# A change to a kernel

A Trainium2 kernel in raw Bass. Each change is traced through the code before it is run; then its result is given, and at the end why.

## The inputs

The reference program's inputs, by name, type and shape:

~~~text
x: float32 [10000, 512]
src: int32 [2500]
dst: int32 [2500]
L0_gnn_W_self: float32 [3, 512, 512]
L0_gnn_W_neigh: float32 [3, 512, 512]
L0_gnn_b: float32 [3, 512]
L0_mix_Wq: float32 [512, 512]
L0_mix_bq: float32 [512]
L0_mix_Wk: float32 [512, 512]
L0_mix_bk: float32 [512]
L0_mix_Wv: float32 [512, 512]
L0_mix_bv: float32 [512]
L0_mix_Wp: float32 [512, 512]
L0_mix_bp: float32 [512]
L0_mix_gamma_q: float32 [1]
L0_mix_beta_q: float32 [1]
L0_mix_gamma_k: float32 [1]
L0_mix_beta_k: float32 [1]
L0_mix_qG1: float32 [64, 64]
L0_mix_qG2: float32 [64, 64]
L0_mix_kG1: float32 [64, 64]
L0_mix_kG2: float32 [64, 64]
L0_ffn_Wg: float32 [512, 8]
L0_ffn_W1: float32 [8, 512, 32]
L0_ffn_b1: float32 [8, 32]
L0_ffn_W2: float32 [8, 32, 512]
L0_ffn_b2: float32 [8, 512]
~~~

## The kernel

This version passes the check below. Parts that the changes do not touch are left out, as marked.

~~~python
from contextlib import ExitStack
import numpy as np
import concourse.bass as bass
from concourse import mybir
F32 = mybir.dt.float32
F32R = mybir.dt.float32r
I32 = mybir.dt.int32
U32 = mybir.dt.uint32
ACT = mybir.ActivationFunctionType
ALU = mybir.AluOpType
AX = mybir.AxisListType
P = 128
PT = 125
J = 4
GT = PT * J
PA = 112
D = 512
# ... lines 18 to 27 left out
def need(eng, sem, value):
    if isinstance(value, int) and value <= 0:
        return
    eng.wait_ge(sem, value)
def alone(eng, waited):
    eng.sem_inc(waited, 1)
def tile_steps(eng, body, first, end, groups, peeled=2):
# ... lines 35 to 54 left out
def load_pair(eng, tile, dram, g, j0, sem):
    for part, view in rows_of(dram, g, j0, j0 + 2):
        eng.dma_start(tile[part, j0:j0 + 2, :], view).then_inc(sem, 16)
# ... lines 58 to 60 left out
class Pass:
# ... lines 62 to 66 left out
        self.pool_waited, self.dve_waited, self.sp_waited = (self.sem(n) for n in ("pool_waited", "dve_waited", "sp_waited"))
# ... lines 68 to 72 left out
    def sb(self, name, shape, dt=F32):
        return self.ctx.enter_context(self.nc.sbuf_tensor(f"{self.name}_{name}", shape, dt))
    def ps(self, name, shape=(P, 512), dt=F32):
        return self.ctx.enter_context(self.nc.psum_tensor(f"{self.name}_{name}", list(shape), dt))
    def sem(self, name):
        self.sems.append(self.nc.alloc_semaphore(f"{self.name}_{name}"))
        return self.sems[-1]
# ... lines 80 to 89 left out
    def load(self, sp, first=0, end=None):
        for i, dram in list(enumerate(self.drams))[first:end]:
# ... lines 92 to 126 left out
def build_pass_a(nc, k, arg, N, E, acc):
    G = N // GT
    assert E // PT == G
    with Pass(nc, "a") as w:
# ... lines 131 to 144 left out
        phq, pout = w.sb("phq", [PT, J, D]), w.sb("pout", [PT, J, D])
        stat, mv = w.sb("stat", [PT, J, 6]), w.sb("mv", [PT, J, 2])
        var, rstd = w.sb("var", [PT, J]), w.sb("rstd", [PT, J])
        zb_raw, zb = w.sb("zb_raw", [P, 2, C]), w.sb("zb", [P, 2, C])
# ... lines 149 to 155 stand in the diff
        k_full, p1_full, sk_full, q_full, t_full = (w.sem(n) for n in ("k_full", "p1_full", "sk_full", "q_full", "t_full"))
# ... lines 157 to 161 left out
        gz_done, half_done, phi_done, ph_hi, ph_lo, kacc_done, acc_done, p1_done = (w.sem(n) for n in (
            "gz_done", "half_done", "phi_done", "ph_hi", "ph_lo", "kacc_done", "acc_done", "p1_done"))
        xn_out = w.sem("xn_out")
        p_out = [w.sem(f"p_out{i}") for i in range(2)]
# ... lines 166 to 193 left out
        def is_last(g):
            return isinstance(g, int) and g == G - 1
        block = w.block()
        @block.sync
        def _(sp):
# ... lines 199 to 206 left out
            for i, z in enumerate("kq"):
                for m in range(2):
                    for d in range(2):
                        sp.dma_start(g_raw[d * R:(d + 1) * R, i, m * P + d * R:m * P + (d + 1) * R],
                                     arg[f"L0_mix_{z}G{m + 1}"]).then_inc(g_in, 16)
# ... lines 212 to 219 stand in the diff
                sp.dma_start(k.bias[:, l, :], arg["L0_gnn_b"][l:l + 1, :].partition_broadcast(P)).then_inc(rows_in, 16)
            sp.dma_start(k.bp[:, :], arg["L0_mix_bp"].rearrange("(o n) -> o n", o=1).partition_broadcast(P)).then_inc(rows_in, 16)
            def body(g):
                sp.wait_ge(xn_done, J * (g + 1))
                alone(sp, w.sp_waited)
                if not is_last(g):
                    load_group(sp, x, arg["x"], g + 1, x_in)
                for i in range(2):
                    store_pair(sp, k.hs[0], xn, g, 2 * i, xn_out)
                for i in range(2):
                    sp.wait_ge(p1_done, J * g + 2 * i + 2)
                    alone(sp, w.sp_waited)
                    store_pair(sp, k.ps[0], pout, g, 2 * i, p_out[i])
                for i in range(2):
                    sp.wait_ge(phi_done, 2 * J * g + J + 2 * i + 2)
# ... lines 235 to 241 stand in the diff
                sp.wait_ge(p_out[i], 32 * G)
                sp.wait_ge(q_out[i], 32 * G)
# ... lines 244 to 250 stand in the diff
            def rstds(g):
                pool.wait_ge(aggr, J * (g + 1))
                alone(pool, w.pool_waited)
                pool.tensor_scalar(var[:, :], mv[:, :, 1], LN_EPS, None, ALU.add).then_inc(var_done, 1)
                pool.wait_ge(var_done, g + 1)
                pool.tensor_tensor(rstd[:, :], var[:, :], k.minus_half[0:PT, 0:J], ALU.pow).then_inc(rstd_done, 1)
            def body(g):
                for j in range(J):
                    pool.wait_ge(xn_done, J * g + j + 1)
                    need(pool, acc_done, J * (g - 1) + j + 1)
                    alone(pool, w.pool_waited)
                    pool.tensor_copy(xs[0][:, j, :], xn[:, j, :]).then_inc(xs_hi, 1)
                    pool.wait_ge(xs_hi, J * g + j + 1)
                    pool.tensor_tensor(xs[1][:, j, :], xn[:, j, :], xs[0][:, j, :].bitcast(F32), ALU.subtract).then_inc(xs_lo, 1)
                if not is_last(g):
                    rstds(g + 1)
                for j in range(J):
                    pool.wait_ge(phi_done, 2 * J * g + j + 1)
                    need(pool, acc_done, J * (g - 1) + j + 1)
                    alone(pool, w.pool_waited)
                    pool.tensor_copy(ph[0][:, j, :], phk[:, j % 2, :]).then_inc(ph_hi, 1)
                    pool.wait_ge(ph_hi, J * g + j + 1)
                    pool.tensor_tensor(ph[1][:, j, :], phk[:, j % 2, :], ph[0][:, j, :].bitcast(F32), ALU.subtract).then_inc(ph_lo, 1)
                    need(pool, kacc_done, J * g + j)
                    pool.tensor_tensor(k.kacc[:, :], k.kacc[:, :], phk[:, j % 2, :], ALU.add).then_inc(kacc_done, 1)
                pool.wait_ge(edge_ready, 4 * (g + 1))
                alone(pool, w.pool_waited)
                at = bass.IndirectOffsetOnAxis(ap=rank_i[:, :], axis=0)
                pool.indirect_dma_start(out=k.edges_sorted[:, :], out_offset=at, in_=k.edge[:, :], in_offset=None).then_inc(scattered, 16)
                pool.indirect_dma_start(out=k.dst_sorted[:, :], out_offset=at, in_=k.edge[:, 1:2], in_offset=None).then_inc(scattered, 16)
# ... lines 281 to 348 left out
        def _(act):
# ... lines 350 to 358 left out
            def sketch(g, q):
                def square(j):
# ... lines 361 to 369 left out
                    act.activation(out, half[:, j % 2, :], ACT.Square, scale=float(R) ** -0.5).then_inc(phi_done, 1)
                for j in range(J):
                    for b in range(2):
# ... lines 373 to 375 left out
                        act.activation(gz[:, b, :].rearrange("p (a r) -> p a r", a=2),
                                       ring[n][0:PT, :].rearrange("p (a m r) -> p a m r", a=2, m=2)[:, :, 0, :],
                                       ACT.Copy).then_inc(gz_done, 1)
# ... lines 379 to 381 left out
            def body(g):
                if isinstance(g, int) and g == 0:
                    wt.split_hi(act, WS)
                project(g, 0, k_full, k_hi)
                if isinstance(g, int) and g == 0:
# ... lines 387 to 397 stand in the diff
                    turn(g + 1)
                sketch(g, 1)
# ... lines 400 to 402 left out
            turn(0)
# ... lines 404 to 410 stand in the diff
                    if j:
                        dve.wait_ge(stats, J * g + j)
                        alone(dve, w.dve_waited)
                        dve.bn_aggr(mv[:, j - 1, :], stat[:, j - 1, :]).then_inc(aggr, 1)
# ... lines 415 to 420 stand in the diff
                need(dve, t_hi, J * g)
                for j in range(J):
                    dve.tensor_scalar(xn[:, j, :], x[:, j, :], mv[:, j, 0:1], rstd[:, j:j + 1], ALU.subtract, ALU.mult).then_inc(xn_done, 1)
            def turn(g):
                for j in range(J):
                    dve.wait_ge(t_hi, J * g + j + 1)
                    dve.tensor_tensor(xt[1][:, :, j * PT:(j + 1) * PT], ring[j][:, 0:GT].rearrange("p (c t) -> p c t", c=C),
                                      xt[0][:, :, j * PT:(j + 1) * PT].bitcast(F32), ALU.subtract).then_inc(t_done, 1)
            def project(g, i, hi_done, done):
                for m in range(C):
                    dve.wait_ge(hi_done, C * g + m + 1)
                    dve.scalar_tensor_tensor(zt[1][:, m, :], ring[m][:, 0:GT], zb[:, i, m:m + 1], zt[0][:, m, :].bitcast(F32),
                                             ALU.add, ALU.subtract).then_inc(done, 1)
# ... lines 434 to 444 left out
            def rank_edges(g):
                d, low, half_row = k.edge_dst[:, bass.ds(g, 1)], k.edge_low[:, bass.ds(g, 1)], E // 2
                done = 6 * g
                for i in range(4):
                    need(dve, counted, done + i)
                    dve.tensor_scalar(hit[:, :], k.drow[0:PT, (i % 2) * half_row:(i % 2 + 1) * half_row], (d, low)[i // 2], 0.0,
                                      ALU.is_lt, ALU.add, accum_out=count[:, i:i + 1]).then_inc(counted, 1)
# ... lines 452 to 456 left out
                dve.tensor_scalar(own, own, -0.5, None, ALU.add).then_inc(counted, 1)
                need(dve, scattered, 32 * g)
                dve.scalar_tensor_tensor(rank[:, :], count[:, 0:1], count[:, 1:2], count[:, 4:5], ALU.add, ALU.add).then_inc(edge_step, 1)
                dve.scalar_tensor_tensor(below[:, :], count[:, 2:3], -1.0, count[:, 3:4], ALU.add, ALU.add).then_inc(edge_step, 1)
                dve.tensor_copy(k.edge[:, 0:1], k.edge_src[:, bass.ds(g, 1)]).then_inc(edge_ready, 1)
                dve.tensor_copy(k.edge[:, 1:2], d).then_inc(edge_ready, 1)
                dve.wait_ge(edge_step, 2 * g + 2)
                dve.tensor_tensor(k.edge[:, 2:3], rank[:, :], below[:, :], ALU.subtract).then_inc(edge_ready, 1)
                dve.tensor_copy(rank_i[:, :], rank[:, :]).then_inc(edge_ready, 1)
            def body(g):
                if isinstance(g, int) and g == 0:
                    wt.split_lo(dve, WS)
                project(g, 0, k_hi, k_done)
                if isinstance(g, int) and g == 0:
# ... lines 471 to 478 stand in the diff
                    dve.wait_ge(edges_in, 48)
                    dve.tensor_copy(k.drow[0:PT, 0:E], k.drow[0:PT, 0:E].bitcast(I32)).then_inc(cast, 1)
                    dve.tensor_copy(k.edge_dst[:, :], k.edge_dst[:, :].bitcast(I32)).then_inc(cast, 1)
                    dve.tensor_copy(k.edge_src[:, :], k.edge_src[:, :].bitcast(I32)).then_inc(cast, 1)
                    dve.wait_ge(cast, 3)
                    dve.tensor_scalar(k.edge_low[:, :], k.edge_dst[:, :], -0.75, None, ALU.add).then_inc(cast, 1)
                    dve.wait_ge(cast, 4)
                rank_edges(g)
# ... lines 487 to 492 stand in the diff
                dve.tensor_scalar(zb[:, i, :], zb_raw[:, i, :], gam[:, 2 * i:2 * i + 1], gam[:, 2 * i + 1:2 * i + 2],
                                  ALU.mult, ALU.add).then_inc(zb_done, 2)
# ... lines 495 to 497 left out
def build_neighbours(nc, k, arg, l, N, E):
    T = E // PT
    PE1 = PT + 1
    with Pass(nc, f"z{l}") as w:
        ahead = Weights(w, [arg["L0_gnn_W_self"][l + 1]], kept=k.w_self) if l < 2 else None
        got, index = w.sb("got", [PT, J, D]), w.sb("index", [PT, J], I32)
# ... lines 504 to 509 left out
        pagg = [w.ps(f"pagg{i}") for i in range(2)]
        pz = [w.ps(f"pz{i}") for i in range(2)]
# ... lines 512 to 519 stand in the diff
            return not isinstance(n, int) or 0 <= n < T
        def steps(eng, body):
            tile_steps(eng, body, -J, T, T // J, 1)
        @block.sync
        def _(sp):
# ... lines 525 to 543 stand in the diff
                n, jn = s + 2, (j + 2) % J
# ... lines 545 to 549 left out
                if ok(n):
                    need(pool, split_lo, n - J + 1)
                    alone(pool, w.pool_waited)
                    pool.tensor_copy(index[:, j:j + 1], k.src[:, bass.ds(n, 1)]).then_inc(index_done, 1)
                    pool.wait_ge(index_done, n + 1)
# ... lines 555 to 569 stand in the diff
            def body(s, j):
                n, jn = s + 2, (j + 2) % J
                if ok(n):
                    act.wait_ge(gathered[jn], 16 * ((n - jn) // J + 1))
                    need(act, sum_full, n - 1)
                    act.activation(split[0][:, j % 2, :], got[:, jn, :], ACT.Copy).then_inc(split_hi, 1)
                if ahead and isinstance(s, int) and s >= T - C:
                    ahead.split_chunk_hi(act, s - (T - C))
                n, r = s + 1, slot2(j + 1)
                if ok(n):
# ... lines 580 to 585 stand in the diff
            def body(s, j):
                n, r = s + 1, slot2(j + 1)
                if ok(n):
                    pe.wait_ge(same_done, n + 1)
                    pe.wait_ge(split_lo, n + 1)
                    need(pe, agg_done, C * (n - 1))
                    for c in range(C):
                        for i in range(2):
                            mm = pe.matmul(pagg[r][:, c * PE1:(c + 1) * PE1], split[i][:, r, c * P:(c + 1) * P], same[:, r, :],
                                           start=(i == 0), stop=(i == 1))
                    mm.then_inc(sum_full, 1)
                r = j % 2
                if ok(s):
                    pe.wait_ge(agg_lo, s + 1)
                    need(pe, z_done, s - 1)
                    for c in range(C):
                        mm = three(pe, pz[r][0:PT, :], aggs[0][:, r, c, 0:PT], aggs[1][:, r, c, 0:PT], k.w_neigh[0][:, c, :], k.w_neigh[1][:, c, :],
                                   c == 0, c == C - 1)
                    mm.then_inc(z_full, 1)
            steps(pe, body)
        @block.vector
        def _(dve):
            def body(s, j):
                n, r = s + 1, slot2(j + 1)
                if ok(n):
# ... lines 611 to 614 left out
                    for c in range(C):
                        dve.scalar_tensor_tensor(agg[:, r, c, :], first_run[:, r, :], agg[:, 1 - r, c, PT:PE1], pagg[r][:, c * PE1:(c + 1) * PE1],
                                                 ALU.mult, ALU.add).then_inc(agg_done, 1)
                if ahead and isinstance(s, int) and s >= T - C:
                    ahead.split_chunk_lo(dve, s - (T - C))
                m, q = s + 2, j % 2
                if ok(m):
                    need(dve, agg_done, C * (m - 1))
                    need(dve, sum_full, m - 1)
                    dve.tensor_scalar(same[:, q, :], k.drow[0:PT, bass.ds(m * PT, PE1)], k.dst[:, bass.ds(m, 1)], None, ALU.is_equal).then_inc(same_done, 1)
                    dve.tensor_scalar(first_run[:, q, :], k.drow[:, bass.ds(m * PT, PE1)], k.drow[:, bass.ds(m * PT, 1)], None, ALU.is_equal).then_inc(first_done, 1)
# ... lines 626 to 635 stand in the diff
def build_layer(nc, k, arg, l, N, E):
    G = N // GT
    NT = G * J
# ... lines 639 to 647 stand in the diff
        pout = w.sb("pout", [PT, J, D])
# ... lines 649 to 659 stand in the diff
            return (n - j) // J
        def ok(n):
            return not isinstance(n, int) or 0 <= n < NT
        def steps(eng, body):
            tile_steps(eng, body, -SUM - 4, NT, G)
        @block.sync
        def _(sp):
# ... lines 667 to 681 stand in the diff
                    alone(sp, w.sp_waited)
                    store_pair(sp, k.ps[l], pout, group(s, j), j - 1, p_out[j // 2])
            for i in range(2):
                load_pair(sp, pin, k.ps[l - 1], 0, 2 * i, p_in[i])
            steps(sp, body)
            for i in range(2):
                sp.wait_ge(h_out[i], 32 * G)
# ... lines 689 to 704 stand in the diff
                    pool.wait_ge(ss_done, n + 1)
                    alone(pool, w.pool_waited)
# ... lines 707 to 716 stand in the diff
            def body(s, j):
# ... lines 718 to 728 stand in the diff
                m = s + 1
                if ok(m):
                    r = (j + 1) % 2
# ... lines 732 to 752 stand in the diff
                if ok(m):
                    r = (j + 1) % 2
# ... lines 755 to 766 stand in the diff
            def body(s, j):
                m = s + 1
                if ok(m):
                    r, jm = (j + 1) % 2, (j + 1) % J
                    pe.wait_ge(h_done, m + 1)
                    need(pe, t_lo, m - 1)
                    for c in range(C):
                        mm = pe.transpose(pt[r][:, c * PT:(c + 1) * PT], h[:, jm, c * P:(c + 1) * P], k.ident[0:PT, 0:PT])
                    mm.then_inc(t_full, 1)
                if ok(s):
                    r = j % 2
                    pe.wait_ge(t_lo, s + 1)
                    need(pe, p_done, s - 1)
                    for c in range(C):
                        mm = three(pe, pp[r][0:PT, :], ht[0][:, r, c, :], ht[1][:, r, c, :], k.w_self[0][:, c, :], k.w_self[1][:, c, :], c == 0, c == C - 1)
                    mm.then_inc(p_full, 1)
            steps(pe, body)
def build_attention_matrix(nc, k, arg, acc, m_hi, m_lo, N, E):
    T = E // PT
    with Pass(nc, "m") as w:
# ... lines 787 to 794 left out
        loaded, a_done, sum_full, sum_done, t_full, t_done, zeroed, kv_full, outer_done, kv_done, m_full, m_done, hi_done, lo_done = (w.sem(n) for n in (
# ... lines 796 to 799 left out
        after = w.sb("after", [PT, T])
        own, is_last, inner, shift, target, row = (w.sb(n, [PT, T]) for n in ("own", "is_last", "inner", "shift", "target", "row"))
        own_i = w.sb("own_i", [PT, T], I32)
        edges_in, row_in, own_done, edge_step, target_done = (w.sem(n) for n in ("edges_in", "row_in", "own_done", "edge_step", "target_done"))
# ... lines 804 to 847 left out
        def _(dve):
            dve.wait_ge(sum_full, 1)
            dve.tensor_copy(ksum[:, :], bank[0][:, :]).then_inc(sum_done, 1)
            dve.wait_ge(sum_done, 1)
            dve.tensor_copy(k.ksum[:, :], ksum[0:PT, :]).then_inc(sum_done, 1)
# ... lines 853 to 857 left out
            dve.tensor_copy(own[:, :], own_i[:, :]).then_inc(edge_step, 1)
            dve.tensor_copy(k.src[:, :], cols[:, :, 0]).then_inc(edge_step, 1)
# ... lines 860 to 873 stand in the diff
            dve.wait_ge(outer_done, C)
            dve.wait_ge(zeroed, 1)
            for c in range(C):
                dve.wait_ge(kv_full, c + 1)
                for b in range(2):
                    one = slice(b * R, (b + 1) * R)
                    dve.tensor_tensor(kv[one, c, one], bank[c][one, one], outer[one, c, one], ALU.add).then_inc(kv_done, 1)
            ahead.split_lo(dve, 0)
# ... lines 882 to 889 stand in the diff
    HC = FE // P
    S = 32
    FH = FE + P
    with Pass(nc, "d") as w:
# ... lines 894 to 898 left out
        one_raw, one = w.sb("one_raw", [2 * S, PT]), w.sb("one", [2 * S, PT], F32R)
# ... lines 900 to 906 stand in the diff
        den, den_eps, rden = w.sb("den", [PT, H]), w.sb("den_eps", [PT, H]), w.sb("rden", [PT, H])
# ... lines 908 to 924 left out
        b_ty, b_tq, b_mix, b_ts, b_w1, b_w2 = (w.ps(n) for n in ("b_ty", "b_tq", "b_mix", "b_ts", "b_w1", "b_w2"))
# ... lines 926 to 934 stand in the diff
        ty_full, ty_hi, ty_lo, hid_full, top_done, gap_done, index_found, tanh_done, gelu_done = (w.sem(n) for n in (
# ... lines 936 to 939 left out
        def group(n, j):
            return (n - j) // J
        def ok(n):
            return not isinstance(n, int) or 0 <= n < NT
        def steps(eng, body):
            tile_steps(eng, body, -6, NT + 4, G)
        @block.sync
        def _(sp):
# ... lines 948 to 960 left out
            def body(s, j):
                n, jn = s + 1, (j + 1) % J
                if ok(n) and jn % 2 == 1 and ok(n + J):
                    sp.wait_ge(xh_done, n + 1)
                    alone(sp, w.sp_waited)
                    load_pair(sp, xin, arg["x"], group(n, jn) + 1, jn - 1, x_in[jn // 2])
                n, jn = s + 2, (j + 2) % J
                if ok(n) and jn % 2 == 1 and ok(n + J):
                    sp.wait_ge(qn_done, n + 1)
                    alone(sp, w.sp_waited)
                    load_pair(sp, qin, k.phi_q, group(n, jn) + 1, jn - 1, q_in[jn // 2])
                    sp.wait_ge(h_done, n + 1)
                    alone(sp, w.sp_waited)
                    load_pair(sp, pin, k.ps[2], group(n, jn) + 1, jn - 1, p_in[jn // 2])
                n = s - 4
                if ok(n) and j % 2 == 1:
                    sp.wait_ge(res_done, n + 1)
                    alone(sp, w.sp_waited)
                    store_pair(sp, out, res, group(n, j), j - 1, o_out[j // 2])
            steps(sp, body)
            for i in range(2):
                sp.wait_ge(o_out[i], 32 * G)
        @block.gpsimd
        def _(pool):
# ... lines 985 to 990 left out
            pool.wait_ge(expert_set, 1)
# ... lines 992 to 1007 stand in the diff
                    pool.wait_ge(aggr, n + 1)
                    alone(pool, w.pool_waited)
                    pool.tensor_scalar(var[:, :], mv[:, r, 1:2], LN_EPS, None, ALU.add).then_inc(var_done, 1)
# ... lines 1011 to 1014 left out
                if ok(n):
                    pool.wait_ge(ss_done, n + 1)
                    alone(pool, w.pool_waited)
# ... lines 1018 to 1028 stand in the diff
                    pool.wait_ge(h_done, n + 1)
                    need(pool, x2_done, n - 1)
                    pool.tensor_tensor(xh[:, jn % 2, :], xin[:, jn, :], h[:, jn % 2, :], ALU.add).then_inc(xh_done, 1)
                n = s + 4
                if ok(n):
# ... lines 1034 to 1043 stand in the diff
            def body(s, j):
                n = s + 1
# ... lines 1046 to 1052 left out
                if ok(n):
                    if isinstance(s, int) and s == 4:
# ... lines 1055 to 1086 left out
                if isinstance(s, int) and s == 2:
# ... lines 1088 to 1095 left out
                        mm = three(pe, b_w1[0:PT, 0:FG], yt[0][:, j % 2, part], yt[1][:, j % 2, part], w1[0][:, c, :], w1[1][:, c, :], False, c == C - 1)
                    mm.then_inc(hid_full, 1)
# ... lines 1098 to 1108 stand in the diff
            def hidden_weights():
                act.wait_ge(w_in, 16 * (NE + 2))
                act.activation(b1[:, :], b1_raw[:, :], ACT.Copy).then_inc(w_hi, 1)
                act.activation(w1[0][:, :, :], w1_raw[:, :, :], ACT.Copy).then_inc(w_hi, 1)
            def output_weights():
                act.wait_ge(w2_in, 64)
                act.activation(w2[:, :, :], w2_raw[:, :, :], ACT.Copy).then_inc(w_hi, 1)
            def body(s, j):
                n = s - 3
                if ok(n):
                    need(act, sh_done, 2 * n)
                    act.wait_ge(gap_done, n + 1)
                    act.activation(th[:, :], gap[:, :], ACT.Tanh, scale=0.5).then_inc(tanh_done, 1)
                    act.wait_ge(index_found, n + 1)
                    act.activation(act_hid[:, :], b_w1[0:PT, 0:FE], ACT.Gelu).then_inc(gelu_done, 1)
                n = s + 1
                if ok(n):
# ... lines 1126 to 1133 stand in the diff
                    need(act, xh_done, n - 1)
                    act.activation(h[:, jn % 2, :], pin[:, jn, :], ACT.Relu, scale=rnorm[:, jn:jn + 1]).then_inc(h_done, 1)
                n, jn = s - 1, (j - 1) % J
                if ok(n):
                    act.wait_ge(shift_done, n + 1)
                    need(act, ty_full, n - 1)
                    act.activation(y[:, jn % 2, :], x2[:, jn, :], ACT.Identity, bias=shift[:, jn % 2:jn % 2 + 1],
# ... lines 1141 to 1147 stand in the diff
                    act.activation(pos[:, :], pos[:, :], ACT.Square, accum_out=ss[:, jn:jn + 1]).then_inc(ss_done, 1)
                n = s - 1
                if ok(n):
                    act.wait_ge(ty_full, n + 1)
                    need(act, hid_full, n - 1)
                    act.activation(yt[0][:, slot2(j - 1), :], b_ty[:, 0:C * PT], ACT.Copy).then_inc(ty_hi, 1)
                n = s - 3
                if ok(n):
                    act.wait_ge(ts_full, n + 1)
                    need(act, out_full, n)
                    act.activation(st[:, :], b_ts[:, 0:(HC + 1) * PT], ACT.Copy).then_inc(ts_hi, 1)
# ... lines 1159 to 1164 left out
        def _(dve):
# ... lines 1166 to 1179 left out
            def body(s, j):
# ... lines 1181 to 1272 left out
                if ok(s):
                    dve.wait_ge(stat_done, s + 1)
                    alone(dve, w.dve_waited)
# ... lines 1276 to 1287 left out
def build(nc, arg, out):
    N = arg["x"].shape[0]
    E = arg["src"].shape[0]
    T = E // PT
    G = N // GT
    assert arg["x"].shape[1] == D and N % GT == 0 and T % J == 0 and T > 2 * J and T == G
# ... lines 1294 to 1305 stand in the diff
        k.ident, k.ones, k.minus_half = sb("ident", [P, P]), sb("ones", [P, P]), sb("minus_half", [P, 8])
        k.bias, k.bp = sb("bias", [P, 3, D]), sb("bp", [P, D])
        k.kacc = sb("kacc", [PT, D])
        k.src, k.dst, k.rdeg = sb("src", [PT, T], I32), sb("dst", [PT, T]), sb("rdeg", [PT, T])
# ... lines 1310 to 1317 stand in the diff
            acc = [held.enter_context(nc.psum_tensor(f"acc{c}", [P, 512], F32)) for c in range(C)]
            build_pass_a(nc, k, arg, N, E, acc)
# ... lines 1320 to 1322 left out
            build_attention_matrix(nc, k, arg, acc, m_hi, m_lo, N, E)
            for l in range(3):
                build_neighbours(nc, k, arg, l, N, E)
                if l < 2:
                    build_layer(nc, k, arg, l + 1, N, E)
        build_pass_d(nc, k, arg, out, m_hi, m_lo, N, E)
def kernel(**inputs):
# ... lines 1330 to 1333 left out
    for name in _INS:
        a = np.ascontiguousarray(inputs[name])
        arrays["in_" + name] = a
        arg[name] = nc.dram_tensor("in_" + name, a.shape, mybir.dt.from_np(a.dtype), kind="ExternalInput").ap()
# ... lines 1338 to 1340 left out
~~~

## The check

Each version is built for the chip and then run in the instruction-level simulator with its race detector on. The run must end, and the outputs must be finite and agree with the reference within bounds. A version can fail by a data race, a semaphore race, a deadlock, NaN or inf, wrong values, a read of memory that it has not written, or a refusal by the build. The simulator fills memory that was never written with NaN and refuses most reads of bytes that still belong to an earlier tile. The race detector takes semaphore waits and drains, with what follows from them, as order. Queue order serves between TensorE's matmuls and transposes, except in the row-tile case below; on another engine it does not order a compute instruction's write after an earlier compute instruction's read, whatever the distance. It also counts as data races, when nothing orders them, two engines on one PSUM bank and 32-partition quadrant, reads included; two matmuls from different row tiles of one tiling mode into one bank and quadrant; and two Pool instructions in which different Q7 cores both read or both write the same 16 partitions, the cores being counted from each operand's start partition. A wait on an engine's compute instruction covers its earlier compute instructions. Most reads of SBUF or PSUM bytes last written under another tensor's name are refused, padding included.

## Change 1, to the kernel above

~~~diff
--- before.py
+++ after.py
@@ -149,7 +149,7 @@
         hit = w.sb("hit", [PT, E // 2])
         count = w.sb("count", [PT, 5])
         rank, below, rank_i = w.sb("rank", [PT, 1]), w.sb("below", [PT, 1]), w.sb("rank_i", [PT, 1], I32)
-        absent, no_dst = w.sb("absent", [PT, N // PT], I32), w.sb("no_dst", [1, 2])
+        no_dst = w.sb("no_dst", [1, 2])
         edges_in, cast, filled, fills_out, rows_in = (w.sem(n) for n in ("edges_in", "cast", "filled", "fills_out", "rows_in"))
         counted, edge_step, edge_ready, scattered = (w.sem(n) for n in ("counted", "edge_step", "edge_ready", "scattered"))
         ring = [w.ps(f"ring{i}") for i in range(4)]
@@ -212,8 +212,7 @@
             sp.dma_start(k.drow[0:PT, 0:E].bitcast(I32), arg["dst"].rearrange("(o e) -> o e", o=1).partition_broadcast(PT)).then_inc(edges_in, 16)
             sp.dma_start(k.edge_dst[:, :].bitcast(I32), arg["dst"].rearrange("(t p) -> p t", p=PT)).then_inc(edges_in, 16)
             sp.dma_start(k.edge_src[:, :].bitcast(I32), arg["src"].rearrange("(t p) -> p t", p=PT)).then_inc(edges_in, 16)
-            sp.wait_ge(filled, 2)
-            sp.dma_start(k.slot_map[0:N, :].rearrange("(p q) o -> p (q o)", p=PT), absent[:, :]).then_inc(fills_out, 16)
+            sp.wait_ge(filled, 1)
             sp.dma_start(k.dst_sorted[E:E + 2, :].rearrange("(a e) o -> a (e o)", a=1), no_dst[:, :]).then_inc(fills_out, 16)
             wt.load(sp, 2)
             for l in range(3):
@@ -235,7 +234,7 @@
                     alone(sp, w.sp_waited)
                     store_pair(sp, k.phi_q, phq, g, 2 * i, q_out[i])
             groups(sp, body)
-            sp.wait_ge(fills_out, 32)
+            sp.wait_ge(fills_out, 16)
             sp.wait_ge(rows_in, 64)
             sp.wait_ge(xn_out, 64 * G)
             for i in range(2):
@@ -244,7 +243,6 @@
         @block.gpsimd
         def _(pool):
             pool.memset(g_raw[:, :, :], 0.0).then_inc(g_zero, 1)
-            pool.memset(absent[:, :], E).then_inc(filled, 1)
             pool.memset(no_dst[:, :], -1.0).then_inc(filled, 1)
             pool.memset(k.kacc[:, :], 0.0).then_inc(kacc_zero, 1)
             pool.wait_ge(kacc_zero, 1)
@@ -387,11 +385,6 @@
                     act.wait_ge(g_in, 128)
                     act.activation(g_hi[:, :, :], g_raw[:, :, :], ACT.Copy).then_inc(g_hi_done, 1)
                     wt.split_hi(act, WQ)
-                for j in range(J):
-                    act.wait_ge(p1_full, J * g + j + 1)
-                    if j % 2 == 0:
-                        need(act, p_out[j // 2], 32 * g)
-                    act.activation(pout[:, j, :], ring[j][0:PT, :], ACT.Copy).then_inc(p1_done, 1)
                 sketch(g, 0)
                 project(g, 1, q_full, q_hi)
                 if not is_last(g):
@@ -404,7 +397,13 @@
             groups(act, body)
         @block.vector
         def _(dve):
-            def norm(g):
+            def bias_rows(g, j0):
+                for j in range(j0, j0 + 2):
+                    dve.wait_ge(p1_full, J * g + j + 1)
+                    if j % 2 == 0:
+                        need(dve, p_out[j // 2], 32 * g)
+                    dve.tensor_tensor(pout[:, j, :], ring[j][0:PT, :], k.bias[0:PT, 0, :], ALU.add).then_inc(p1_done, 1)
+            def norm_stats(g):
                 dve.wait_ge(x_in, 32 * (g + 1))
                 for j in range(J):
                     dve.bn_stats(stat[:, j, :], x[:, j, :]).then_inc(stats, 1)
@@ -415,6 +414,7 @@
                 dve.wait_ge(stats, J * (g + 1))
                 alone(dve, w.dve_waited)
                 dve.bn_aggr(mv[:, J - 1, :], stat[:, J - 1, :]).then_inc(aggr, 1)
+            def norm(g):
                 dve.wait_ge(rstd_done, g + 1)
                 need(dve, xn_out, 64 * g)
                 need(dve, xs_lo, J * g)
@@ -471,8 +471,14 @@
                     dve.wait_ge(g_hi_done, 1)
                     dve.tensor_tensor(g_lo[:, :, :], g_raw[:, :, :], g_hi[:, :, :].bitcast(F32), ALU.subtract).then_inc(g_lo_done, 1)
                     wt.split_lo(dve, WQ)
+                if isinstance(g, int) and g == 0:
+                    dve.wait_ge(rows_in, 64)
+                if not is_last(g):
+                    norm_stats(g + 1)
+                bias_rows(g, 0)
                 if not is_last(g):
                     norm(g + 1)
+                bias_rows(g, 2)
                 sketch(g, 0)
                 project(g, 1, q_hi, q_done)
                 if isinstance(g, int) and g == 0:
@@ -487,6 +493,7 @@
                 if not is_last(g):
                     turn(g + 1)
                 sketch(g, 1)
+            norm_stats(0)
             norm(0)
             dve.wait_ge(small_in, 96)
             for i in range(2):
@@ -512,8 +519,7 @@
         index_done, gathered = w.sem("index_done"), [w.sem(f"gathered{i}") for i in range(J)]
         split_hi, split_lo, same_done, first_done, sum_full, carry_zero, agg_done, agg_hi, agg_lo, z_full, z_done = (w.sem(n) for n in (
             "split_hi", "split_lo", "same_done", "first_done", "sum_full", "carry_zero", "agg_done", "agg_hi", "agg_lo", "z_full", "z_done"))
-        slot = w.sb("slot", [PT, 2], I32)
-        slot_done, slot_out, slots_in = w.sem("slot_done"), w.sem("slot_out"), w.sem("slots_in")
+        row, row_done = w.sb("row", [PT, 2], I32), w.sem("row_done")
         z_out = [w.sem(f"z_out{i}") for i in range(2)]
         block = w.block()
         def ok(n):
@@ -525,19 +531,9 @@
             def body(s, j):
                 if ahead and isinstance(s, int) and s == 1:
                     ahead.load(sp)
-                if l == 0 and isinstance(s, int) and s == T - 1:
-                    sp.wait_ge(slot_out, 16 * T)
-                    sp.dma_start(k.slots[:, :, :], k.slot_map[0:N, :].rearrange("(g p j) o -> p g (j o)", p=PT, j=J)).then_inc(slots_in, 16)
-                if ok(s):
-                    sp.wait_ge(z_done, s + 1)
-                    alone(sp, w.sp_waited)
-                    for a, b in ((0, PA), (PA, PT)):
-                        sp.dma_start(k.z[bass.ds(s * PT + a, b - a), :], z[a:b, j % 2, :]).then_inc(z_out[j % 2], 16)
             steps(sp, body)
             for r in range(2):
-                sp.wait_ge(z_out[r], 16 * T)
-            if l == 0:
-                sp.wait_ge(slots_in, 16)
+                sp.wait_ge(z_out[r], 8 * T)
         @block.gpsimd
         def _(pool):
             def body(s, j):
@@ -555,15 +551,16 @@
                     alone(pool, w.pool_waited)
                     pool.indirect_dma_start(out=got[:, j, :], out_offset=None, in_=k.hs[l][:, :],
                                             in_offset=bass.IndirectOffsetOnAxis(ap=index[:, j:j + 1], axis=0)).then_inc(gathered[j], 16)
-                n = s + 3
-                if l == 0 and ok(n):
-                    need(pool, slot_out, 16 * n)
+                n, q = s, j % 2
+                if ok(n):
+                    need(pool, z_out[q], 16 * ((n - q) // 2))
                     alone(pool, w.pool_waited)
-                    pool.tensor_copy(slot[:, :], k.slot_rows[:, bass.ds(n, 1), :].rearrange("p t c -> p (t c)")).then_inc(slot_done, 1)
-                    pool.wait_ge(slot_done, n + 1)
+                    pool.tensor_copy(row[:, q:q + 1], k.rows[:, bass.ds(n, 1)]).then_inc(row_done, 1)
+                    pool.wait_ge(row_done, n + 1)
+                    pool.wait_ge(z_done, n + 1)
                     alone(pool, w.pool_waited)
-                    pool.indirect_dma_start(out=k.slot_map[:, :], in_offset=None, in_=slot[:, 1:2],
-                                            out_offset=bass.IndirectOffsetOnAxis(ap=slot[:, 0:1], axis=0)).then_inc(slot_out, 16)
+                    pool.indirect_dma_start(out=k.ps[l][:, :], in_offset=None, in_=z[:, q, :], compute_op=ALU.add,
+                                            out_offset=bass.IndirectOffsetOnAxis(ap=row[:, q:q + 1], axis=0)).then_inc(z_out[q], 16)
             steps(pool, body)
         @block.scalar
         def _(act):
@@ -580,6 +577,11 @@
                     act.wait_ge(agg_done, C * (n + 1))
                     need(act, z_full, n - 1)
                     act.activation(aggs[0][:, r, :, :], agg[:, r, :, :], ACT.Copy).then_inc(agg_hi, 1)
+                q = j % 2
+                if ok(s):
+                    act.wait_ge(z_full, s + 1)
+                    need(act, z_out[q], 16 * ((s - q) // 2))
+                    act.activation(z[:, q, :], pz[q][0:PT, :], ACT.Identity, scale=k.rdeg[:, bass.ds(s, 1)]).then_inc(z_done, 1)
             steps(act, body)
         @block.tensor
         def _(pe):
@@ -626,10 +628,6 @@
                 if ok(n):
                     dve.wait_ge(agg_hi, n + 1)
                     dve.tensor_tensor(aggs[1][:, r, :, :], agg[:, r, :, :], aggs[0][:, r, :, :].bitcast(F32), ALU.subtract).then_inc(agg_lo, 1)
-                if ok(s):
-                    dve.wait_ge(z_full, s + 1)
-                    need(dve, z_out[q], 32 * ((s - q) // 2))
-                    dve.scalar_tensor_tensor(z[:, q, :], pz[q][0:PT, :], k.rdeg[:, bass.ds(s, 1)], k.bias[0:PT, l, :], ALU.mult, ALU.add).then_inc(z_done, 1)
             dve.memset(agg[:, 1, :, :], 0.0).then_inc(carry_zero, 1)
             dve.wait_ge(carry_zero, 1)
             steps(dve, body)
@@ -639,9 +637,8 @@
     SUM, NORM = 3, 2
     with Pass(nc, f"l{l}") as w:
         ahead = Weights(w, [arg["L0_gnn_W_neigh"][l]], kept=k.w_neigh)
-        pin, rows = w.sb("pin", [PT, J, D]), w.sb("rows", [PT, J, D])
-        zin, index = w.sb("zin", [PT, J, D]), w.sb("index", [PT, J], I32)
-        junk = w.sb("junk", [PT, D])
+        pin = w.sb("pin", [PT, J, D])
+        junk = w.sb("junk", [PT, 2, D])
         ss, floor, rnorm = w.sb("ss", [PT, J]), w.sb("floor", [PT, J]), w.sb("rnorm", [PT, J])
         h = w.sb("h", [PT, J, D])
         ht = [w.sb(f"ht{i}", [P, 2, C, PT], F32R) for i in "hl"]
@@ -649,11 +646,9 @@
         pt = [w.ps(f"pt{i}") for i in range(2)]
         pp = [w.ps(f"pp{i}") for i in range(2)]
         p_in = [w.sem(f"p_in{i}") for i in range(2)]
-        z_in = [w.sem(f"z_in{i}") for i in range(J)]
         h_out = [w.sem(f"h_out{i}") for i in range(2)]
         p_out = [w.sem(f"p_out{i}") for i in range(2)]
-        prefilled, index_done, sum_done, ss_done, floor_done, rnorm_done, h_done = (w.sem(n) for n in (
-            "prefilled", "index_done", "sum_done", "ss_done", "floor_done", "rnorm_done", "h_done"))
+        ss_done, floor_done, rnorm_done, h_done = (w.sem(n) for n in ("ss_done", "floor_done", "rnorm_done", "h_done"))
         t_full, t_hi, t_lo, p_full, p_done = (w.sem(n) for n in ("t_full", "t_hi", "t_lo", "p_full", "p_done"))
         block = w.block()
         def group(n, j):
@@ -667,15 +662,12 @@
             def body(s, j):
                 if isinstance(s, int) and s == 0:
                     ahead.load(sp)
-                n, jn = s + SUM, (j + SUM) % J
-                if ok(n) and jn % 2 == 1 and ok(n + J):
-                    sp.wait_ge(sum_done, n + 1)
-                    alone(sp, w.sp_waited)
-                    load_pair(sp, pin, k.ps[l - 1], group(n, jn) + 1, jn - 1, p_in[jn // 2])
                 n, jn = s + NORM, (j + NORM) % J
                 if ok(n) and jn % 2 == 1:
                     sp.wait_ge(h_done, n + 1)
                     alone(sp, w.sp_waited)
+                    if ok(n + J):
+                        load_pair(sp, pin, k.ps[l - 1], group(n, jn) + 1, jn - 1, p_in[jn // 2])
                     store_pair(sp, k.hs[l], h, group(n, jn), jn - 1, h_out[jn // 2])
                 if ok(s) and j % 2 == 1:
                     sp.wait_ge(p_done, s + 1)
@@ -689,16 +681,6 @@
                 sp.wait_ge(p_out[i], 32 * G)
         @block.gpsimd
         def _(pool):
-            def gather(n, j):
-                need(pool, sum_done, n - J + 1)
-                alone(pool, w.pool_waited)
-                pool.tensor_copy(index[:, j:j + 1], k.slots[:, :, :].rearrange("p g j -> p (g j)")[:, bass.ds(n, 1)]).then_inc(index_done, 1)
-                pool.wait_ge(prefilled, n + 1)
-                pool.wait_ge(index_done, n + 1)
-                alone(pool, w.pool_waited)
-                pool.indirect_dma_start(out=zin[:, j, :], out_offset=None, in_=k.z[:, :],
-                                        in_offset=bass.IndirectOffsetOnAxis(ap=index[:, j:j + 1], axis=0),
-                                        bounds_check=E - 1, oob_is_err=False).then_inc(z_in[j], 16)
             def body(s, j):
                 n, jn = s + NORM, (j + NORM) % J
                 if ok(n):
@@ -707,10 +689,6 @@
                     pool.tensor_scalar(floor[:, jn:jn + 1], ss[:, jn:jn + 1], NORM_EPS2, None, ALU.max).then_inc(floor_done, 1)
                     pool.wait_ge(floor_done, n + 1)
                     pool.tensor_tensor(rnorm[:, jn:jn + 1], floor[:, jn:jn + 1], k.minus_half[0:PT, 0:1], ALU.pow).then_inc(rnorm_done, 1)
-                if ok(s + 6) and not (isinstance(s, int) and s + 6 < J):
-                    gather(s + 6, (j + 6) % J)
-            for j in range(J):
-                gather(j, j)
             steps(pool, body)
         @block.vector
         def _(dve):
@@ -718,11 +696,9 @@
                 n, jn = s + SUM, (j + SUM) % J
                 if ok(n):
                     dve.wait_ge(p_in[jn // 2], 32 * (group(n, jn) + 1))
-                    dve.wait_ge(z_in[jn], 16 * (group(n, jn) + 1))
+                    need(dve, ss_done, n - 1)
                     need(dve, h_done, n - J + 1)
-                    dve.tensor_tensor(rows[:, jn, :], pin[:, jn, :], zin[:, jn, :], ALU.add).then_inc(sum_done, 1)
-                    dve.wait_ge(sum_done, n + 1)
-                    dve.scalar_tensor_tensor(junk[:, :], rows[:, jn, :], 0.0, rows[:, jn, :], ALU.max, ALU.mult,
+                    dve.scalar_tensor_tensor(junk[:, jn % 2, :], pin[:, jn, :], 0.0, pin[:, jn, :], ALU.max, ALU.mult,
                                              accum_out=ss[:, jn:jn + 1]).then_inc(ss_done, 1)
                 if isinstance(s, int) and 0 <= s - (NT - 2 * J) < C:
                     ahead.split_chunk_lo(dve, s - (NT - 2 * J))
@@ -732,21 +708,20 @@
                     dve.wait_ge(t_hi, m + 1)
                     dve.tensor_tensor(ht[1][:, r, :, :].rearrange("p c t -> p (c t)"), pt[r][:, 0:GT],
                                       ht[0][:, r, :, :].rearrange("p c t -> p (c t)").bitcast(F32), ALU.subtract).then_inc(t_lo, 1)
+                if ok(s):
+                    dve.wait_ge(p_full, s + 1)
+                    need(dve, p_out[j // 2], 32 * group(s, j))
+                    dve.tensor_tensor(pout[:, j, :], pp[j % 2][0:PT, :], k.bias[0:PT, l, :], ALU.add).then_inc(p_done, 1)
             steps(dve, body)
         @block.scalar
         def _(act):
-            def prefill(n, j):
-                need(act, sum_done, n - J + 1)
-                act.activation(zin[:, j, :], k.bias[0:PT, l - 1, :], ACT.Copy).then_inc(prefilled, 1)
-            def body(s, j):
-                if ok(s + 7) and not (isinstance(s, int) and s + 7 < J):
-                    prefill(s + 7, (j + 7) % J)
+            def body(s, j):
                 n, jn = s + NORM, (j + NORM) % J
                 if ok(n):
                     act.wait_ge(rnorm_done, n + 1)
                     need(act, t_full, n - J + 1)
                     need(act, h_out[jn // 2], 32 * group(n, jn))
-                    act.activation(h[:, jn, :], rows[:, jn, :], ACT.Relu, scale=rnorm[:, jn:jn + 1]).then_inc(h_done, 1)
+                    act.activation(h[:, jn, :], pin[:, jn, :], ACT.Relu, scale=rnorm[:, jn:jn + 1]).then_inc(h_done, 1)
                 if isinstance(s, int) and 0 <= s - (NT - 2 * J) < C:
                     ahead.split_chunk_hi(act, s - (NT - 2 * J))
                 m = s + 1
@@ -755,12 +730,6 @@
                     act.wait_ge(t_full, m + 1)
                     need(act, p_full, m - 1)
                     act.activation(ht[0][:, r, :, :].rearrange("p c t -> p (c t)"), pt[r][:, 0:GT], ACT.Copy).then_inc(t_hi, 1)
-                if ok(s):
-                    act.wait_ge(p_full, s + 1)
-                    need(act, p_out[j // 2], 32 * group(s, j))
-                    act.activation(pout[:, j, :], pp[j % 2][0:PT, :], ACT.Copy).then_inc(p_done, 1)
-            for j in range(J):
-                prefill(j, j)
             steps(act, body)
         @block.tensor
         def _(pe):
@@ -860,14 +829,13 @@
             dve.tensor_copy(k.dst[:, :], cols[:, :, 1]).then_inc(edge_step, 1)
             dve.reciprocal(k.rdeg[:, :], cols[:, :, 2]).then_inc(edge_step, 1)
             dve.tensor_tensor(inner[:, :], cols[:, :, 1], after[:, :], ALU.is_equal).then_inc(edge_step, 1)
-            dve.tensor_copy(k.slot_rows[:, :, 1], own_i[:, :]).then_inc(edge_step, 1)
             dve.wait_ge(loaded, 48)
             for c in range(C):
                 dve.tensor_scalar(outer[:, c, :], ksum[:, c * P:(c + 1) * P], bv[:, c:c + 1], None, ALU.mult).then_inc(outer_done, 1)
-            dve.wait_ge(edge_step, 6)
+            dve.wait_ge(edge_step, 5)
             dve.tensor_scalar(is_last[:, :], inner[:, :], -1.0, 1.0, ALU.mult, ALU.add).then_inc(edge_step, 1)
             dve.scalar_tensor_tensor(shift[:, :], k.dst[:, :], float(-N), own[:, :], ALU.add, ALU.subtract).then_inc(edge_step, 1)
-            dve.wait_ge(edge_step, 8)
+            dve.wait_ge(edge_step, 7)
             dve.tensor_tensor(target[:, :], shift[:, :], is_last[:, :], ALU.mult).then_inc(target_done, 1)
             dve.wait_ge(target_done, 1)
             dve.scalar_tensor_tensor(row[:, :], target[:, :], float(N), own[:, :], ALU.add, ALU.add).then_inc(edge_step, 1)
@@ -882,8 +850,8 @@
             for c in range(C):
                 dve.wait_ge(hi_done, c + 1)
                 dve.tensor_tensor(m_lo[:, c, :], mf[:, c, :], m_hi[:, c, :].bitcast(F32), ALU.subtract).then_inc(lo_done, 1)
-            dve.wait_ge(edge_step, 9)
-            dve.tensor_copy(k.slot_rows[:, :, 0], row[:, :]).then_inc(edge_step, 1)
+            dve.wait_ge(edge_step, 8)
+            dve.tensor_copy(k.rows[:, :], row[:, :]).then_inc(edge_step, 1)
 def build_pass_d(nc, k, arg, out, m_hi, m_lo, N, E):
     G = N // GT
     NT = G * J
@@ -900,7 +868,6 @@
         expert = w.sb("expert", [PT, NE])
         expert_i = w.sb("expert_i", [PT, NE], I32)
         pin, qin, xin = (w.sb(n, [PT, J, D]) for n in ("pin", "qin", "xin"))
-        zin, index = w.sb("zin", [PT, J, D]), w.sb("index", [PT, J], I32)
         pos = w.sb("pos", [PT, D])
         ss, floor, rnorm = w.sb("ss", [PT, J]), w.sb("floor", [PT, J]), w.sb("rnorm", [PT, J])
         weighted = w.sb("weighted", [PT, 2, D])
@@ -926,9 +893,8 @@
         one_set, w2_in = w.sem("one_set"), w.sem("w2_in")
         zeroed, expert_set, w_in, w_hi, w_lo, expert_done = (w.sem(n) for n in ("zeroed", "expert_set", "w_in", "w_hi", "w_lo", "expert_done"))
         p_in, q_in, x_in, o_out = ([w.sem(f"{n}{i}") for i in range(2)] for n in ("p_in", "q_in", "x_in", "o_out"))
-        z_in = [w.sem(f"z_in{i}") for i in range(J)]
-        prefilled, index_done, sum_done, relu_done, ss_done, floor_done, rnorm_done, h_done, xh_done = (w.sem(n) for n in (
-            "prefilled", "index_done", "sum_done", "relu_done", "ss_done", "floor_done", "rnorm_done", "h_done", "xh_done"))
+        relu_done, ss_done, floor_done, rnorm_done, h_done, xh_done = (w.sem(n) for n in (
+            "relu_done", "ss_done", "floor_done", "rnorm_done", "h_done", "xh_done"))
         weighted_done, den_done, rden_done, qn_done = (w.sem(n) for n in ("weighted_done", "den_done", "rden_done", "qn_done"))
         tq_full, tq_hi, tq_lo, mix_full, x2_done, stat_done, aggr, var_done, rstd_done, shift_done, y_done = (w.sem(n) for n in (
             "tq_full", "tq_hi", "tq_lo", "mix_full", "x2_done", "stat_done", "aggr", "var_done", "rstd_done", "shift_done", "y_done"))
@@ -992,16 +958,6 @@
             for i in range(2):
                 pool.memset(one_raw[i * S:i * S + 1, :], 1.0).then_inc(one_set, 1)
             pool.wait_ge(one_set, 2)
-            def gather(n, j):
-                need(pool, sum_done, n - J + 1)
-                alone(pool, w.pool_waited)
-                pool.tensor_copy(index[:, j:j + 1], k.slots[:, :, :].rearrange("p g j -> p (g j)")[:, bass.ds(n, 1)]).then_inc(index_done, 1)
-                pool.wait_ge(prefilled, n + 1)
-                pool.wait_ge(index_done, n + 1)
-                alone(pool, w.pool_waited)
-                pool.indirect_dma_start(out=zin[:, j, :], out_offset=None, in_=k.z[:, :],
-                                        in_offset=bass.IndirectOffsetOnAxis(ap=index[:, j:j + 1], axis=0),
-                                        bounds_check=E - 1, oob_is_err=False).then_inc(z_in[j], 16)
             def body(s, j):
                 n, r = s - 1, slot2(j - 1)
                 if ok(n):
@@ -1018,11 +974,6 @@
                     pool.tensor_scalar(floor[:, jn:jn + 1], ss[:, jn:jn + 1], NORM_EPS2, None, ALU.max).then_inc(floor_done, 1)
                     pool.wait_ge(floor_done, n + 1)
                     pool.tensor_tensor(rnorm[:, jn:jn + 1], floor[:, jn:jn + 1], k.minus_half[0:PT, 0:1], ALU.pow).then_inc(rnorm_done, 1)
-                n, jn = s + 3, (j + 3) % J
-                if ok(n):
-                    pool.wait_ge(p_in[jn // 2], 32 * (group(n, jn) + 1))
-                    pool.wait_ge(z_in[jn], 16 * (group(n, jn) + 1))
-                    pool.tensor_tensor(pin[:, jn, :], pin[:, jn, :], zin[:, jn, :], ALU.add).then_inc(sum_done, 1)
                 n, jn = s + 1, (j + 1) % J
                 if ok(n):
                     pool.wait_ge(x_in[jn // 2], 32 * (group(n, jn) + 1))
@@ -1034,10 +985,6 @@
                     pool.wait_ge(q_in[j // 2], 32 * (group(n, j) + 1))
                     need(pool, den_done, 2 * (n - 2) + 1)
                     pool.tensor_tensor(weighted[:, j % 2, :], qin[:, j, :], k.ksum[:, :], ALU.mult).then_inc(weighted_done, 1)
-                if ok(s + 5) and not (isinstance(s, int) and s + 5 < J):
-                    gather(s + 5, (j + 5) % J)
-            for j in range(J):
-                gather(j, j)
             steps(pool, body)
         @block.tensor
         def _(pe):
@@ -1098,11 +1045,6 @@
             steps(pe, body)
         @block.scalar
         def _(act):
-            def prefill(n, j):
-                need(act, sum_done, n - J + 1)
-                act.activation(zin[:, j, :], k.bias[0:PT, 2, :], ACT.Copy).then_inc(prefilled, 1)
-            for j in range(J):
-                prefill(j, j)
             act.activation(bp[:, :], k.bp[0:2 * S, :], ACT.Copy).then_inc(w_hi, 1)
             act.wait_ge(one_set, 2)
             act.activation(one[:, :], one_raw[:, :], ACT.Copy).then_inc(w_hi, 1)
@@ -1126,8 +1068,6 @@
                     act.wait_ge(tq_full, n + 1)
                     need(act, mix_full, n - 1)
                     act.activation(qt[0][:, slot2(j + 1), :], b_tq[:, 0:C * PT], ACT.Copy).then_inc(tq_hi, 1)
-                if ok(s + 6) and not (isinstance(s, int) and s + 6 < J):
-                    prefill(s + 6, (j + 6) % J)
                 n, jn = s + 2, (j + 2) % J
                 if ok(n):
                     act.wait_ge(rnorm_done, n + 1)
@@ -1141,7 +1081,7 @@
                                    scale=rstd[:, jn % 2:jn % 2 + 1]).then_inc(y_done, 1)
                 n, jn = s + 3, (j + 3) % J
                 if ok(n):
-                    act.wait_ge(sum_done, n + 1)
+                    act.wait_ge(p_in[jn // 2], 32 * (group(n, jn) + 1))
                     need(act, ss_done, n)
                     act.activation(pos[:, :], pin[:, jn, :], ACT.Relu).then_inc(relu_done, 1)
                     act.wait_ge(relu_done, n + 1)
@@ -1294,12 +1234,10 @@
     k = Kept()
     def dram(name, shape, dt=F32):
         return nc.dram_tensor("kept_" + name, shape, dt, kind="Internal").ap()
-    k.ps = [dram(f"p{l}", [N, D]) for l in range(3)]
+    k.ps = [dram(f"p{l}", [N + E, D]) for l in range(3)]
     k.hs = [dram(f"h{l}", [N, D]) for l in range(3)]
     k.phi_q = dram("phi_q", [N, D])
-    k.z = dram("z", [E, D])
     k.edges_sorted, k.dst_sorted = dram("edges_sorted", [E, 4]), dram("dst_sorted", [E + 2, 1])
-    k.slot_map = dram("slot_map", [N + E, 1], I32)
     with ExitStack() as ctx:
         def sb(name, shape, dt=F32):
             return ctx.enter_context(nc.sbuf_tensor(name, shape, dt))
@@ -1310,8 +1248,7 @@
         k.drow = sb("drow", [P, E + 2])
         k.edge_src, k.edge_dst, k.edge_low = (sb(n, [PT, T]) for n in ("edge_src", "edge_dst", "edge_low"))
         k.edge, k.earlier = sb("edge", [PT, 4]), sb("earlier", [PT, PT])
-        k.slot_rows = sb("slot_rows", [PT, T, 2], I32)
-        k.slots = sb("slots", [PT, G, J], I32)
+        k.rows = sb("rows", [PT, T], I32)
         k.ksum = sb("ksum", [PT, D])
         build_constants(nc, k)
         with ExitStack() as held:
~~~

### Trace

1. Hunks in the diff's order.
   - Pass a: the `absent` tile and the `slot_map` fill go. The `filled` wait becomes 1 and `fills_out` becomes 16.
   - Pass a, ACT: the copy of `ring[j]` to `pout` goes.
   - Pass a, DVE: `bias_rows` adds `k.bias[.., 0, ..]`, `norm` is split into `norm_stats` and `norm`, and a `rows_in` wait is added.
   - Neighbours: `slot` gives way to `row [PT,2]` I32. SP no longer stores z, and its final wait is `8*T`. Pool scatters `z` into `k.ps[l]` with `compute_op=ALU.add`. ACT makes `z` instead of DVE.
   - Layer: `rows`, `zin` and the gather go, `junk` gets two slots, and DVE writes `pout` with the bias.
   - Matrix: `edge_step` targets drop by one, and `k.rows` is written.
   - Pass d: gather, prefill and sum go, and ACT waits on `p_in`.
   - Build: `k.ps` becomes `[N + E, D]`; `k.z`, `slot_map` and `slots` go.

2. Fill semaphores. Pool now increments `filled` once (`no_dst`), and SP waits for 1. One fill DMA gives 16, and the final wait is 16. Both match.

3. `rows_in`: three bias DMAs and one `bp` DMA give 64, and DVE waits for 64 at g = 0 before its first bias read. SP issues them before `body(0)`. Whether `wt.load(sp, 2)` blocks is in lines left out. The bias add has one PSUM input and one SBUF input, which is legal on DVE.

4. Does the early `norm_stats(g + 1)` overwrite `mv` under `norm(g)`? It begins with `x_in >= 32*(g+2)`. SP loads x for g+1 only after `xn_done >= J*(g+1)`, so all four reads of `norm(g)` are over. Pool's read of `mv` ended before `rstd_done`, which `norm(g)` waited for. Closed.

5. Can pass a lock up?
   - For g = 0, DVE gives `aggr` 8, then `bias_rows(0,0)` waits `p1_full` 1 and 2.
   - `norm(1)` waits `rstd_done` 2. Pool reaches `rstds(1)` after its four xs steps on xn(0), with no `acc_done` need at g = 0. `bias_rows(0,2)` then runs.
   - For a middle g, pool needs `acc_done` J*g, the accumulation of g-1.
   - PE's order is left out. The printed waits show no cycle.
   - SP waits `p1_done` J*g+2, then J*g+4, which fits the 2+2 split. `p_out[1]` at j = 2 needs 32*g from the previous group. Holds.

6. Matrix counts: own, src, dst, rdeg and inner make 5. `is_last` and `shift` make 7, `row` makes 8. The waits 5, 7 and 8 match. The value of `row` is `(dst - N - own)*is_last + N + own`: dst for the last edge of a run, and N+own for every other edge.

7. Neighbours, z path.
   - ACT at s = 0 waits `z_full` 1 and writes `z[:,0,:]`. At s = 2 it needs `z_out[0]` 16, and at s = T-1 (q = 1) it needs 16*(T-2)/2.
   - Pool has the same `z_out` need before it overwrites `row[:, q]`, waits `row_done` n+1 for the index, and `z_done` n+1 for the data.
   - Each `z_out` gets T/2 scatters, so 8*T is right.
   - PE keeps `need(pe, z_done, s - 1)`, which covers ACT's read of `pz` two steps back.
   - ACT reads `k.rdeg[:, ds(s,1)]` as a per-partition scale, which is legal.

8. Does pool blocking on `z_done` starve the gathers? `index` column j with the need `n - J + 1` fits n = s+4. ACT at s needs the gather of s+2, issued in pool's step s-2, ahead of that step's z wait. No cycle appears.

9. Is the accumulate legal? It is issued from GpSimd, and the Trainium skill's DMA page ties accumulate during DMA to SWDGE. Both sides are fp32. Indices within one DMA are unique: each dst has one last edge, and N+own is unique.

10. Two scatters may be in flight. Scatter n waits only for n-2, since `z_out` alternates. Scatters n-1 and n both name `k.ps[l][:, :]`, and each reads and writes. Their actual rows are disjoint by step 6, so no real byte is shared. The removed slot scatter waited for all earlier ones (`16 * n`); this one does not. A detector that takes the whole named range would call it a race; the real rows do not collide. This stays a possibility.

11. What does the accumulate read? The DMA page says an accumulate reads its destination and writes it later.
    - For rows 0..N-1, pass a stores `pout` for l = 0, and `build_layer` stores it for l = 1 and 2, all with `p_out` waited.
    - For rows N..N+E-1, `k.ps` has just grown by E rows. `store_pair` writes groups 0..G-1 only, which is rows below N. The diff adds no fill of the extra rows.
    - The old `slot_map` tail was written by a plain scatter, so it needed no earlier content. Here the tail is an operand of an add.
    - Tile 0 of layer 0 holds 125 sorted edges. Any run of two or more edges to one dst sends its first edge to row N+own, a read of never-written DRAM that the simulator has filled with NaN.
    - The NaN sum lands in the dump row. Later loads take groups below G, so outputs would not carry it, but the read itself has happened.

12. Layer.
    - `junk` slot n%2 is rewritten after `ss_done` n-1, which covers n-2. The `ss` column is rewritten after `h_done` n-J+1, which follows pool's floor.
    - `pin` is reloaded after `h_done` n+1, which follows `ss_done` through `rnorm_done`.
    - DVE's `pout` uses `p_out[j//2]` at 32*group, and PE's `p_done` need is s-1. The last trip, s = NT-1, stores and reaches 32*G.
    - The bias index l matches the later sum in `k.ps[l]`. Rows without edges keep p + bias, as intended.

13. Pass d. ACT waits `p_in` 32*(group+1) before Relu. SP reloads `pin` after `h_done`, which follows ACT's own reads. Pool's earlier read of the `ss` column is covered by `rnorm_done`, which ACT waits for in the same step before the new Square. Closed.

14. Ranking. Semaphores, values and ordering on real rows hold. The accumulate onto rows N.. of `k.ps[l]` reads unwritten memory from the first scatter on any schedule, given one repeated dst. The possible objection to overlapping scatters comes second, at tile 1. The forecast is a failure by a read of never-written DRAM, which could surface as NaN on the way. The uncertainty is whether the checker looks at an accumulate's destination in DRAM; if not, the version would pass.

Verdict before the run: it reads memory that it has not written, or goes out of bounds (chance of passing: 40 in 100).

### Result

The version passed the check. It also gave the right result on a Trainium2 chip.

## Why change 1 passed

A near version failed with a data race:

~~~text
RaceCondition: Single-core race (core 0)
WRITE(l1_junk) without proper synchronization with prior op WRITE(l1_junk) which is DVE instruction #1309, but this WRITE is only synchronized with DVE instructions through #1308.
[cut]
~~~

From that version to this one:

~~~diff
--- before.py
+++ after.py
@@ -639,5 +639,5 @@
         ahead = Weights(w, [arg["L0_gnn_W_neigh"][l]], kept=k.w_neigh)
         pin = w.sb("pin", [PT, J, D])
-        junk = w.sb("junk", [PT, D])
+        junk = w.sb("junk", [PT, 2, D])
         ss, floor, rnorm = w.sb("ss", [PT, J]), w.sb("floor", [PT, J]), w.sb("rnorm", [PT, J])
         h = w.sb("h", [PT, J, D])
@@ -697,6 +697,7 @@
                 if ok(n):
                     dve.wait_ge(p_in[jn // 2], 32 * (group(n, jn) + 1))
+                    need(dve, ss_done, n - 1)
                     need(dve, h_done, n - J + 1)
-                    dve.scalar_tensor_tensor(junk[:, :], pin[:, jn, :], 0.0, pin[:, jn, :], ALU.max, ALU.mult,
+                    dve.scalar_tensor_tensor(junk[:, jn % 2, :], pin[:, jn, :], 0.0, pin[:, jn, :], ALU.max, ALU.mult,
                                              accum_out=ss[:, jn:jn + 1]).then_inc(ss_done, 1)
                 if isinstance(s, int) and 0 <= s - (NT - 2 * J) < C:
~~~

The layer pass is where the near version broke. The old DVE body ran `dve.wait_ge(sum_done, n + 1)` just before each write of `junk[:, :]`. That wait was on a DVE add issued after the previous `junk` write, and a wait on an engine's compute instruction covers its earlier compute instructions. Removing `rows` removed that wait too.

The near version kept one `junk` buffer, and no printed wait replaced the lost one. Its message names two DVE writes of `l1_junk`, the earlier being #1309, with order only through #1308. They are likely the `scalar_tensor_tensor` writes of consecutive tiles. The message decides the rule: DVE issue order alone does not order two writes of the same bytes.

This version writes `junk[:, jn % 2, :]` after `need(dve, ss_done, n - 1)`. J is 4, so slot parity follows n. Tile 5 writes slot 1, last written by tile 3. `ss_done` 4 means tiles 0 to 3 are finished. Tile 4 may still be in flight, in slot 0.

The accumulating scatter holds as well. The last edge of a run goes to its dst row, and every other edge goes to row N+own. Layers and pass d load only groups 0 to G-1, rows below N, so the unfilled tail reaches no output.

The trace in hindsight. Step 11 went wrong. It noted correctly that `k.ps = [dram(f"p{l}", [N + E, D]) ...]` gains rows that nothing fills, then took the check's rule against reads of unwritten memory to cover the DRAM destination of `compute_op=ALU.add`, which no printed rule says. The run shows no such refusal. The same step had the fact that pointed to a pass: `load_pair(sp, pin, k.ps[l - 1], ...)` and the pass d load take groups below G, and the gather reads `k.hs[l]`, so whatever the tail holds is dropped. Step 14 called that read certain on any schedule, given one repeated dst, and forecast a failure from it, while leaving open whether the checker looks there at all.

Step 10 kept overlapping scatters as a possible race. The rows of step 6 are disjoint, and the pass shows no objection. Step 12 treated `junk` correctly in one clause, but did not list the removed `sum_done` wait that had protected it, and step 14 did not rank it. The other counts checked hold: 8*T, 5/7/8 for `edge_step`, and 64 for `rows_in`.

To carry over. When a change deletes an intermediate instruction and the wait on it, list every later write on that engine which the wait had ordered, scratch outputs included. For an accumulating scatter with fp32 dump rows in DRAM, follow who loads those rows before calling unfilled ones a failure.
